# A change to a kernel

A Trainium2 kernel in raw Bass. Each change is traced through the code before it is run; then its result is given, and at the end why.

## The inputs

From the reference program:

~~~python
kernel_name = 'mk_flamingo_gated_d2_seqx_r8_3fdc34'
~~~

The reference program's inputs, by name, type and shape:

~~~text
x: float32 [4, 256, 256]
itok_BxS_13_99985: int32 [4, 256]
ctx_2048: float32 [4, 256, 256]
mask_BxSxS2_ff0: float32 [4, 256, 256]
g_xattn: float32 [2]
g_ffn: float32 [2]
L0_ffn_w_gate: float32 [1024, 256]
L0_ffn_w_up: float32 [1024, 256]
L0_ffn_w_down: float32 [256, 1024]
L1_xattn_wq: float32 [256, 256]
L1_xattn_bq: float32 [256]
L1_xattn_wk: float32 [256, 256]
L1_xattn_bk: float32 [256]
L1_xattn_wv: float32 [256, 256]
L1_xattn_bv: float32 [256]
L1_xattn_wo: float32 [256, 256]
L1_xattn_bo: float32 [256]
L1_ffn_positions: int32 [2, 128]
L1_ffn_ln1_w: float32 [256]
L1_ffn_ln2_w: float32 [256]
L1_ffn_q_w: float32 [3072, 256]
L1_ffn_kv_w: float32 [4160, 256]
L1_ffn_o_w: float32 [256, 2048]
L1_ffn_gate_w: float32 [16, 256]
L1_ffn_w1: float32 [16, 352, 256]
L1_ffn_w2: float32 [16, 256, 176]
L1_ffn_sh_gu_w: float32 [704, 256]
L1_ffn_sh_down_w: float32 [256, 352]
~~~

## The kernel

This version passes the check below. Parts that the changes do not touch are left out, as marked.

~~~python
import concourse.bass as bass
from concourse import mybir
from contextlib import ExitStack
P = 128
B, S, D = 4, 256, 256
T = B * S // P
TB = S // P
C = D // P
E0 = 4
VOCAB = 12500
F0 = 1024
FC = F0 // P
XH, XD = 16, 16
XG = 4
XA = XG * XD + XG
NH, HD, QHD = 16, 128, 192
# ... lines 17 to 19 left out
CH = -(-(E1 * I1 + SHI) // P)
LAST = E1 * I1 + SHI - (CH - 1) * P
# ... lines 22 to 24 left out
SCALE = float(QHD) ** -0.5
XSCALE, WSCALE, QSCALE, HSCALE = 2.0 ** 6, 2.0 ** 8, 2.0 ** 6, 2.0 ** 2
# ... lines 27 to 34 stand in the diff
    with ctx:
        def sb(name, shape, dt=f32):
            return ctx.enter_context(nc.sbuf_tensor(name, shape, dt))
        def sem(name):
            return ctx.enter_context(nc.semaphore(name))
        xs = sb("xs", [P, T, D])
        ctxT_sb = sb("ctxT_sb", [P, C, B * S])
        hid = sb("hid", [P, T, D])
        armK = sb("armK", [P, 16384])
# ... lines 44 to 51 stand in the diff
        thB = temps[:, 1024:2048].rearrange("p (j n) -> p j n", j=2)
        pB = temps[:, 2048:3072]
        qB = temps[:, 3072:3584].bitcast(bf16)
        qTB = temps[:, 3584:4096].bitcast(bf16).rearrange("p (c n) -> p c n", c=FC)
# ... lines 56 to 63 stand in the diff
        scores = armR[:, 0:8192].rearrange("p (r h s) -> p r h s", r=2, h=XH)
        vaug = armR[:, 8192:8192 + T * XH * XA].rearrange("p (t h a) -> p t h a", t=T, h=XH)
        probT = armR[:, 16896:20992].rearrange("p (h l n) -> p h l n", h=XH, l=TB)
        wraw = armR[:, 0:6144].rearrange("p (k n) -> p k n", k=3)
        xw = armR[:, 18944:20992].rearrange("p (k c n) -> p k c n", k=4, c=C)
# ... lines 69 to 72 left out
        SB = (4, 7)
# ... lines 74 to 103 left out
        qk = armW[:, 0:1024].bitcast(fp16).rearrange("p (r k n) -> p r k n", r=2, k=2)
        probD = armW[:, 1024:1792].rearrange("p (r n) -> p r n", r=2)
        probDT = armW[:, 1792:2560].rearrange("p (r n) -> p r n", r=2)
        thE = armW[:, 0:1024].rearrange("p (r n) -> p r n", r=2)
# ... lines 108 to 117 stand in the diff
        qb = sb("qb", [P, 2, D], bf16)
        qTb = sb("qTb", [P, 2, C, P], bf16)
        bqb, bvb, bob = sb("bqb", [P, D]), sb("bvb", [P, D]), sb("bob", [P, D])
        swb = sb("swb", [P, 4, P])
        xwb, xwT = (xw8[:, C * D * k:C * D * k + C * D].bitcast(bf16).rearrange("p (k c n) -> p k c n", k=2, c=C)
                    for k in range(2))
        gw = sb("gw", [P, C, E1])
        tok_i = sb("tok_i", [P, T], mybir.dt.int32)
        tok = sb("tok", [P, T])
        ge = sb("ge", [P, 3, T])
# ... lines 128 to 134 stand in the diff
                JOB[key] = len(JOB)
        ask(("A", 0), ("A", 1))
# ... lines 137 to 154 left out
        wsum, wsc, thr = sb("wsum", [P, 3]), sb("wsc", [P, 3]), sb("thr", [P, 6])
# ... lines 156 to 159 left out
        rdC = sb("rdC", [P, XH])
        mxD, nmD, rsD, riD = (sb(n, [P, 2, 2]) for n in ("mxD", "nmD", "rsD", "riD"))
        lg = sb("lg", [P, 2, 8, E1])
        lw = sb("lw", [P, 2, 3 * E1], bf16)
        wqo = hid[:, 0:4, :].rearrange("p (k c) n -> p k c n", k=2)
        diag = hid[:, 4:6, :].rearrange("p a (i n) -> p (a i) n", i=2)
# ... lines 166 to 180 stand in the diff
            sem("a_" + n) for n in "h hTp hTs z zsel th gu guTp guTs y x1".split())
        b_xq, b_xqTp, b_xqTs, b_gu, b_th, b_p, b_q, b_qTp, b_qTs, b_d, b_x2 = (
            sem("b_" + n) for n in "xq xqTp xqTs gu th p q qTp qTs d x2".split())
        (c_xq, c_xqTp, c_xqTs, c_qp, c_q, c_qTp, c_qTs, c_s, c_sm, c_nm, c_p, c_pTp, c_pTs, c_pv, c_pvs, c_oT, c_o,
         c_oqTp, c_oqTs, c_op, c_x3) = (
            sem("c_" + n) for n in "xq xqTp xqTs qp q qTp qTs s sm nm p pTp pTs pv pvs oT o oqTp oqTs op x3".split())
        (d_h, d_xn, d_vo, d_vofree, d_qkp, d_qs, d_s, d_sm, d_nm, d_e, d_p, d_pTp, d_pTs, d_a, d_as) = (
            sem("d_" + n) for n in "h xn vo vofree qkp qs s sm nm e p pTp pTs a as".split())
        (e_x2, e_x2Tp, e_x2Ts, e_lg, e_lgs, e_ex, e_w, e_wTp, e_wTs, e_gu, e_wb, e_th, e_gud, e_act, e_dn, e_acc, e_yT,
         e_yt, e_out, e_prod, e_hi) = (
            sem("e_" + n) for n in "x2 x2Tp x2Ts lg lgs ex w wTp wTs gu wb th gud act dn acc yT yt out prod hi".split())
        w_hi, w_lo, d_xT2, d_qh, d_ah, trib_ready, d_op, d_added = (sem(n) for n in "w_hi w_lo d_xT2 d_qh d_ah trib_ready d_op d_added".split())
# ... lines 193 to 226 left out
        def misc_plan():
            uses = [("Th", 0)]
            for i in range(FRONT):
                for kind, t in (("TxB", i - 1), ("TqB", i - 2), ("Tg", i), ("To", i - 5), ("Dn", i - 2), ("Toq", i - 5),
                                ("Th", i + 1), ("op", i - 5), ("TxC", i - 2), ("qp", i - 2), ("TqC", i - 2)):
                    if 0 <= t < T:
                        uses.append((kind, t))
            for n, use in enumerate(uses):
                MISC[use] = n
# ... lines 236 to 241 stand in the diff
        @block.sync
# ... lines 243 to 250 stand in the diff
            sp.dma_start(tri[:, :], tri_d).then_inc(ld["tri"], 16)
            for i in range(2):
                sp.dma_start(maskt[:, i, :], mask[i]).then_inc(ld_mask[i], 16)
# ... lines 254 to 260 stand in the diff
            sp.wait_ge(c_pv, XG * T)
            sp.dma_start(armR[:, 16896:20992], vwT).then_inc(ld["vw"], 16)
            sp.wait_ge(c_x3, T)
            sp.dma_start(armK[:, 9216:12288], owT[:, 0:3 * PIECE]).then_inc(ld["ow"], 16)
            sp.dma_start(sel, sel_d).then_inc(ld["sel"], 16)
            for k, (lo, hi) in enumerate(LOADS):
                if k == 1:
                    sp.wait_ge(w_lo, SPLIT["v", PIECES - 1] + 1)
                    sp.dma_start(raw_piece("o", PIECES - 1), owT[:, 3 * PIECE:4 * PIECE]).then_inc(ld["ow_last"], 16)
                    sp.wait_ge(w_lo, SPLIT["o", PIECES - 1] + 1)
                    sp.wait_ge(d_vo, VO["V", B - 1, NV - 1] + 1)
                if k == 2:
                    sp.wait_ge(d_a, B * NH)
                sp.dma_start(armR[:, place[lo]:place[lo] + WCH * (hi - lo)],
                             w_moe[:, WCH * lo:WCH * hi]).then_inc(ld_moe[k], 16)
            for t in range(T):
                sp.wait_ge(e_out, t + 1)
                sp.dma_start(out[:, t, :], xs[:, t, :]).then_inc(st_out, 16)
            sp.wait_ge(st_out, 16 * T)
        @block.gpsimd
        def _(pool):
# ... lines 282 to 308 stand in the diff
            def run(ins):
                steps[0] += 1
# ... lines 311 to 313 left out
            def step(ins):
                run(ins)
                settle()
            V = nc.vector
            def ln_stats(job, src, eps):
                job = JOB[job]
                step(V.bn_stats(st[:, :], src))
                step(V.bn_aggr(mv[:, job, :], st[:, :]))
                V.tensor_scalar(powin[:, job:job + 1], mv[:, job, 1:2], eps, None, ALU.add).then_inc(pow_in, 1)
            def ln_norm(job, src, dst):
# ... lines 324 to 331 stand in the diff
            dve.wait_ge(ld["tok"], 16)
            step(V.tensor_copy(tok[:, :], tok_i[:, :]))
            for e in range(1, E0):
                run(V.tensor_scalar(ge[:, e - 1, :], tok[:, :], float(e * (VOCAB // E0)), None, ALU.is_ge))
            settle()
            run(V.tensor_scalar(em[:, 0, :], ge[:, 0, :], -1.0, 1.0, ALU.mult, ALU.add))
            run(V.tensor_tensor(em[:, 1, :], ge[:, 0, :], ge[:, 1, :], ALU.subtract))
            run(V.tensor_tensor(em[:, 2, :], ge[:, 1, :], ge[:, 2, :], ALU.subtract))
            run(V.tensor_copy(em[:, 3, :], ge[:, 2, :]))
            settle()
# ... lines 342 to 355 stand in the diff
                dve.wait_ge(ld["wqo"], 32)
                rows4 = [wqo[:, k, c, :] for k in range(2) for c in range(C)]
                for i, w in enumerate(rows4):
# ... lines 359 to 362 left out
                for i, w in enumerate(rows4):
                    V.tensor_scalar(diag[:, i, :], ident[:, :], xwc[:, i, 1:2], None, ALU.mult).then_inc(diag_ready, 1)
                    run(V.tensor_scalar(w, w, xwc[:, i, 2:3], MAGIC, ALU.mult, ALU.add))
                settle()
                for i, w in enumerate(rows4):
# ... lines 368 to 374 stand in the diff
            def ternary(k):
                dst = (gub[:, 0, :, :], gub[:, 1, :, :], dnb[:, :, :])[k].rearrange("p c n -> p (c n)")
                step(V.tensor_scalar(dst, wraw[:, k, :], thr[:, 3 + k:4 + k], None, ALU.is_lt))
                V.scalar_tensor_tensor(dst, wraw[:, k, :], thr[:, k:k + 1], dst, ALU.is_gt,
# ... lines 379 to 386 stand in the diff
                    dve.wait_ge(a_hTp, t)
                ln_norm(("A", t), xs[:, t, :], hbuf[:, 0, :]).then_inc(a_h, 1)
# ... lines 389 to 401 left out
            def x1(t):
# ... lines 403 to 431 left out
            def b_quant(t):
# ... lines 433 to 443 left out
                V.tensor_scalar(qB, pB, MAGIC, None, ALU.subtract).then_inc(b_q, 1)
            def b_back(t):
                dve.wait_ge(b_d, t + 1)
                V.scalar_tensor_tensor(xs[:, t, :], bank[misc_bank("Dn", t)][:, 0:D], cb[:, t, 0:1], xs[:, t, :],
                                       ALU.mult, ALU.add).then_inc(b_x2, 1)
            def c_front(t):
# ... lines 450 to 452 left out
                if t >= 1:
                    dve.wait_ge(c_qTp, t)
# ... lines 455 to 459 left out
            def c_query(t):
                dve.wait_ge(c_qp, t + 1)
                dve.wait_ge(c_xq, t + 1)
# ... lines 463 to 469 stand in the diff
                    if t >= 2:
                        dve.wait_ge(c_pTp, T * (t - 1))
                dve.wait_ge(c_s, T * t + k + 1)
# ... lines 473 to 478 left out
                if k % 2 == 1:
                    dve.wait_ge(c_sm, XH * t + 2 * k + 2)
                    V.tensor_scalar(nmC[:, t % 2, 2 * k - 2:2 * k + 2], mxC[:, t % 2, 2 * k - 2:2 * k + 2], -1.0,
                                    None, ALU.mult).then_inc(c_nm, 1)
            def c_out(t):
# ... lines 484 to 492 left out
                quant_round(obuf, cc[:, t, 4:8], oq[:, :]).then_inc(c_o, 1)
            def c_back(t):
# ... lines 495 to 498 left out
                V.scalar_tensor_tensor(xs[:, t, :], obuf, tg[:, 1:2], xs[:, t, :], ALU.mult,
                                       ALU.add).then_inc(c_x3, 1)
            def d_stats(t):
                ln_stats(("D", t), xs[:, t, :], 1e-5)
            def d_square(t):
# ... lines 504 to 513 left out
                V.tensor_scalar(powin[:, j:j + 1], mv[:, j, 1:2], 1e-6, None, ALU.add).then_inc(pow_in, 1)
            def d_scale(t):
                j = JOB["R", t]
                dve.wait_ge(pow_out, j + 1)
                V.tensor_scalar(hbuf[:, t % TB, :], hid[:, t, :], rstd[:, j:j + 1], None, ALU.mult).then_inc(d_xn, 1)
            def vo_read(key):
# ... lines 520 to 525 left out
                if kind in "TX":
                    if n == 0:
                        dve.wait_ge(ld["ln"], 32)
# ... lines 529 to 533 left out
                    full, hi, lo = (a[:, :, P * t:P * t + P] for a in (ctxT_sb, xT2[:, 0], xT2[:, 1]))
                    step(V.tensor_scalar(hi, full, XSCALE, None, ALU.mult))
                    V.scalar_tensor_tensor(lo, full, XSCALE, hi, ALU.mult, ALU.subtract).then_inc(d_xT2, 1)
# ... lines 537 to 540 left out
                elif kind == "G":
                    L = lg[:, u, :, :]
                    step(V.tensor_reduce(L[:, 0, 8:9], bank[p][:, 0:E1], AX.X, ALU.max, negate=True))
                    V.tensor_scalar(L[:, 1, :], bank[p][:, 0:E1], L[:, 0, 8:9], None, ALU.add).then_inc(d_vofree, 1)
                else:
                    dve.wait_ge(e_w, t + 1)
                    dve.wait_ge(ld["sel"], 16)
                    dve.wait_ge(d_vo, n + 1)
                    V.tensor_copy(wTb[:, P * t:P * t + P], halfs(p)[0:3 * E1, 0:P]).then_inc(d_vofree, 1)
            def split_lo(kind, n):
                w = split_piece(kind, n)
                dve.wait_ge(w_hi, SPLIT[kind, n] + 1)
                V.scalar_tensor_tensor(w[:, 1, :], raw_piece(kind, n), WSCALE, w[:, 0, :], ALU.mult,
                                       ALU.subtract).then_inc(w_lo, 1)
            int8_weights()
            for i in range(FRONT):
                a, g, m, s, o = (0 <= i - n < T for n in (0, 1, 2, 3, 5))
                if a:
# ... lines 559 to 574 stand in the diff
                    for u in range(TB):
# ... lines 576 to 583 stand in the diff
                if i + 1 < T:
                    a_norm(i + 1)
# ... lines 586 to 588 left out
                    ternary(1)
                if a:
# ... lines 591 to 614 stand in the diff
                    b_quant(i - 1)
                if i == 1:
                    ternary(2)
# ... lines 618 to 623 stand in the diff
                    ln_stats(("A", i + 2), xs[:, i + 2, :], 1e-5)
                if i == FRONT - 3:
                    for stage in (d_stats, d_square, d_scale):
                        for u in range(TB):
                            stage(u)
# ... lines 629 to 643 left out
            def d_qk_lo(g):
                dve.wait_ge(d_qh, g + 1)
                V.scalar_tensor_tensor(qk[:, g % 2, 1, :], bank[g % 2][:, :], QSCALE / (XSCALE * WSCALE),
                                       qk[:, g % 2, 0, :], ALU.mult, ALU.subtract).then_inc(d_qs, 1)
            def d_attn_lo(g):
                dve.wait_ge(d_ah, g + 1)
                V.scalar_tensor_tensor(attnT[:, g % 2, 1, :], bank[5][:, 0:S], QSCALE, attnT[:, g % 2, 0, :],
                                       ALU.mult, ALU.subtract).then_inc(d_as, 1)
# ... lines 652 to 658 left out
            def e_square(t):
# ... lines 660 to 664 left out
                V.tensor_scalar(powin[:, j:j + 1], mv[:, j, 1:2], 1e-6, None, ALU.add).then_inc(pow_in, 1)
# ... lines 666 to 696 left out
            dve.wait_ge(ld["tri"], 16)
            V.tensor_copy(trib[:, :], tri[:, :]).then_inc(trib_ready, 1)
            G = B * NH
            for i in range(STEPS):
# ... lines 701 to 720 left out
                for u in range(TB):
                    before, after = TB * (b - 1) + u, TB * (b + 1) + u
# ... lines 723 to 730 left out
            for n in range(2 * CH):
                half, c = divmod(n, CH)
                r, rows = n % 2, P if c < CH - 1 else LAST
# ... lines 734 to 736 left out
                if c < ROUTED:
                    V.tensor_tensor(g, g, bank[2 * r + 1][0:rows, :], ALU.mult).then_inc(e_gud, 1)
                    dve.wait_ge(e_gud, n + 1)
                    dve.wait_ge(e_wb, half * ROUTED + c + 1)
# ... lines 741 to 755 left out
                V.tensor_tensor(actE[0:rows, r, 1, :], g, actE[0:rows, r, 0, :], ALU.subtract).then_inc(e_act, 1)
            for t in range(T):
                dve.wait_ge(e_yt, t + 1)
                step(V.scalar_tensor_tensor(hid[:, t, :], bank[t % 2][:, 0:D], YSCALE, hid[:, t, :], ALU.mult, ALU.add))
                V.scalar_tensor_tensor(xs[:, t, :], hid[:, t, :], tg[:, 3:4], xs[:, t, :], ALU.mult,
                                       ALU.add).then_inc(e_out, 1)
# ... lines 762 to 771 stand in the diff
            act.wait_ge(ld["gates"], 16)
            A.activation(tg[:, :], gcol[:, :], ACT.Tanh).then_inc(tg_ready, 1)
            def copy(dst, src, s):
                A.copy(dst, src).then_inc(s, 1)
# ... lines 776 to 780 left out
            def a_tanh(t):
# ... lines 782 to 784 left out
                A.activation(ubuf, zbuf, ACT.Tanh, scale=0.5).then_inc(a_th, 1)
# ... lines 786 to 795 left out
            def b_tanh(t, j):
# ... lines 797 to 801 left out
                A.activation(thB[:, j, :], bank[0][:, :], ACT.Tanh, scale=cb[:, t, 3:4]).then_inc(b_th, 1)
# ... lines 803 to 807 left out
            def c_xT(t):
# ... lines 809 to 811 left out
                copy(qTb[:, 1, :, :], halfs(misc_bank("TxC", t))[:, 0:D], c_xqTs)
            def c_qT(t):
# ... lines 814 to 820 stand in the diff
                    sc = scores[:, t % 2, h, :]
                    ins = A.activation(sc, sc, ACT.Exp, bias=nmC[:, t % 2, h:h + 1])
                ins.then_inc(c_p, 1)
            def c_pT(t, n):
                act.wait_ge(c_pTp, T * t + n + 1)
                if t >= 1:
                    act.wait_ge(c_pv, XG * (t - 1) + n // 2 + 1)
                copy(probT[:, 2 * n:2 * n + 2, :, :], bank[5][:, :], c_pTs)
            def c_oT_(t):
                act.wait_ge(c_pv, XG * (t + 1))
                if t >= 1:
                    act.wait_ge(c_oT, t)
                copy(oT_sb[:, :, :], bank[6][0:XA, :], c_pvs)
            def c_oqT(t):
                act.wait_ge(c_oqTp, t + 1)
# ... lines 836 to 848 stand in the diff
                    if k:
                        act.wait_ge(wabs_ready, k)
                    A.activation(armR[:, 6144:8192], wraw[:, k, :], ACT.Abs,
                                 accum_out=wsum[:, k:k + 1]).then_inc(wabs_ready, 1)
            def split_hi(kind, n):
                for k, (lo, hi) in enumerate(LOADS):
                    if (kind, n) == ("moe", lo):
                        act.wait_ge(ld_moe[k], 16)
                if kind in "kqv" and n == 0:
                    act.wait_ge(ld[kind + "w"], 16)
# ... lines 859 to 865 stand in the diff
                    act.wait_ge(d_vo, VO["V", B - 1, TB - 1] + 1)
                if SPLIT[kind, n]:
                    act.wait_ge(w_lo, SPLIT[kind, n])
# ... lines 869 to 875 stand in the diff
                    b_xT(i - 1)
                if a:
                    a_tanh(i)
                if i == 0:
                    magnitudes()
                if r:
# ... lines 882 to 893 stand in the diff
                    c_exp(i - 3, 0)
                if o:
                    c_oqT(i - 5)
                if r:
# ... lines 898 to 903 stand in the diff
                if m:
                    c_xT(i - 2)
# ... lines 906 to 929 left out
            def route_exp(b):
                for u in range(TB):
                    act.wait_ge(d_vofree, VO["G", b, u] + 1)
                    A.activation(lg[:, u, 1, :], lg[:, u, 1, :], ACT.Exp).then_inc(e_ex, 1)
            G = B * NH
            act.wait_ge(ternary_ready, 3)
            for i in range(STEPS):
                b, h = divmod(i, NH)
                if 4 <= i < G + 4:
# ... lines 939 to 942 left out
                    A.activation(attnT[:, g % 2, 0, :], bank[5][:, 0:S], ACT.Copy, scale=QSCALE).then_inc(d_ah, 1)
# ... lines 944 to 972 left out
            for n in range(2 * CH):
                half, c = divmod(n, CH)
                r, rows = n % 2, P if c < CH - 1 else LAST
# ... lines 976 to 984 left out
                if c < ROUTED:
                    act.wait_ge(e_prod, half * ROUTED + c + 1)
# ... lines 987 to 990 left out
                copy(actE[0:rows, r, 0, :], thE[0:rows, r, :], e_hi)
                if c == CH - 1:
                    act.wait_ge(e_dn, n + 1)
                    for k in range(C):
                        copy(ctxT_sb[:, k, 512 * half:512 * half + 512], bank[6 + k][:, :], e_yT)
        @block.tensor
# ... lines 997 to 1021 stand in the diff
                if n >= 2:
                    before, tile = MISC_USES[n - 2]
                    pe.wait_ge(READER[before], tile + 1)
                return misc_bank(kind, t)
            def transposes(p, src, n, identity, done):
                for c in range(n):
                    last = Tr(p[:, P * c:P * c + P], src[:, P * c:P * c + P], identity)
                last.then_inc(done, 1)
# ... lines 1030 to 1091 left out
            def c_project(t):
# ... lines 1093 to 1095 left out
                pe.wait_ge(swb_ready, 3)
                for i in range(C):
                    last = M(bank[p][:, 0:D], qTb[:, 1, i, :], xwT[:, 0, i, :], start=i == 0, stop=i == C - 1)
                last.then_inc(c_qp, 1)
# ... lines 1100 to 1115 stand in the diff
                pe.wait_ge(c_p, XG * t + n // 2 + 1)
                if m >= 1:
                    pe.wait_ge(c_pTs, m)
                for i in range(4):
                    h, l = 2 * n + i // 2, i % 2
                    last = Tr(bank[5][:, P * i:P * i + P], scores[:, t % 2, h, P * l:P * l + P], ident[:, :])
                last.then_inc(c_pTp, 1)
            def c_pv_(t, g):
                pe.wait_ge(c_pTs, T * t + 2 * g + 2)
                if t == 0 and g == 0:
                    pe.wait_ge(v_ready, XG * T)
# ... lines 1127 to 1150 left out
            def vo_make(key):
# ... lines 1152 to 1164 left out
                elif kind == "G":
                    pe.wait_ge(d_vofree, VO["X", b, u] + 1)
                    pe.wait_ge(ld["gw"], 16)
# ... lines 1168 to 1183 left out
            def d_qk(g):
# ... lines 1185 to 1193 left out
                for k, kind in enumerate("qk"):
                    for i in range(C):
                        for m, (w_, x_) in enumerate(PARTS):
                            last = M(bank[g % 2][:, S * k:S * k + S],
                                     split_piece(kind, q)[:, w_, 512 * i + HD * at:512 * i + HD * at + HD],
# ... lines 1199 to 1205 stand in the diff
                a, g, m, s, r, o = (0 <= i - n < T for n in range(6))
# ... lines 1207 to 1222 stand in the diff
                    b_tq(i - 2)
                unit(0)
# ... lines 1225 to 1232 left out
                if m:
                    b_down(i - 2)
# ... lines 1235 to 1241 stand in the diff
                            for n in range(C):
                                at = 512 * k + D * n + P * c
# ... lines 1244 to 1261 left out
                unit(4)
                if i == 1:
# ... lines 1264 to 1270 stand in the diff
                unit(5)
# ... lines 1272 to 1279 left out
            def d_score(g):
# ... lines 1281 to 1292 left out
                M(s[:, 2 * P:3 * P], identb[:, :], trib[:, :], start=False, stop=True).then_inc(d_s, 1)
# ... lines 1294 to 1309 left out
            def d_project(g):
# ... lines 1311 to 1315 left out
                if g == 0:
                    pe.wait_ge(c_sm, XH * T)
# ... lines 1318 to 1343 left out
            def e_down(n):
                half, c = divmod(n, CH)
                r, rows = n % 2, P if c < CH - 1 else LAST
                pe.wait_ge(e_act, n + 1)
                if n == 0:
                    pe.wait_ge(d_added, B)
# ... lines 1350 to 1357 left out
            for n in range(2 * CH):
                half, c = divmod(n, CH)
                r, rows = n % 2, P if c < CH - 1 else LAST
# ... lines 1361 to 1364 left out
                if n == 0:
                    pe.wait_ge(ld["sel"], 16)
# ... lines 1367 to 1398 left out
def kernel(**inputs):
# ... lines 1400 to 1403 left out
    def tiles(a):
        a = a.reshape(-1, P, a.shape[-1])
        return np.ascontiguousarray(a.transpose(1, 0, 2))
    def rows(v):
        return np.ascontiguousarray(np.broadcast_to(v.reshape(1, -1), (P, v.size)))
    def flat(a):
        return np.ascontiguousarray(a.reshape(P, -1))
    def pieces(w):
# ... lines 1412 to 1418 stand in the diff
    w1, w2 = g["L1_ffn_w1"], g["L1_ffn_w2"]
    sgu, sdn = g["L1_ffn_sh_gu_w"], g["L1_ffn_sh_down_w"]
    pad = np.zeros((CH * P - E1 * I1 - SHI, D), np.float32)
    up = np.concatenate([w1[:, I1:, :].reshape(-1, D), sgu[SHI:], pad])
    gate = np.concatenate([w1[:, :I1, :].reshape(-1, D), sgu[:SHI], pad])
    down = np.concatenate([w2.transpose(0, 2, 1).reshape(-1, D), sdn.T, pad])
# ... lines 1425 to 1428 left out
    qw = g["L1_ffn_q_w"].reshape(NH, QHD, D)[:, :HD, :].reshape(NH * HD, D)
    kv = g["L1_ffn_kv_w"]
    arrays = {
        "x": tiles(g["x"].reshape(-1, D)),
        "itok": np.ascontiguousarray(g["itok_BxS_13_99985"].reshape(T, P).T),
        "ctxT": tiles(g["ctx_2048"].reshape(-1, D).T),
        "mask": np.ascontiguousarray(g["mask_BxSxS2_ff0"].reshape(T, P, S)),
        "gates": rows(np.concatenate([g["g_xattn"], g["g_ffn"]])),
        "w_gate": flat(tiles(g["L0_ffn_w_gate"].T)),
# ... lines 1438 to 1448 stand in the diff
        "ln2c": np.ascontiguousarray(g["L1_ffn_ln2_w"].reshape(C, P).T),
        "qwT": pieces(qw),
        "kwT": pieces(kv[:NH * HD]),
        "vwT": pieces(kv[NH * HD:2 * NH * HD]),
# ... lines 1453 to 1459 stand in the diff
    for n, a in arrays.items():
        aps[n] = nc.dram_tensor("in_" + n, a.shape, mybir.dt.from_np(a.dtype), kind="ExternalInput").ap()
    aps["sel_d"] = aps["sel_d"].bitcast(mybir.dt.bfloat16)
    out = nc.dram_tensor("out_y", (P, T, D), mybir.dt.float32, kind="ExternalOutput").ap()
    flamingo(nc, out=out, **aps)
# ... lines 1465 to 1467 left out
~~~

## The check

Each version is built for the chip and then run in the instruction-level simulator with its race detector on. The run must end, and the outputs must be finite and agree with the reference within bounds. A version can fail by a data race, a semaphore race, a deadlock, NaN or inf, wrong values, a read of memory that it has not written, or a refusal by the build. The simulator fills memory that was never written with NaN and refuses most reads of bytes that still belong to an earlier tile.

## Change 1, to the kernel above

~~~diff
--- before.py
+++ after.py
@@ -27,8 +27,8 @@
 ASCALE = HSCALE / (WSCALE * XSCALE) ** 2
 YSCALE = 0.5 / (HSCALE * WSCALE)
 AHEAD = 4
-def flamingo(nc, x, itok, ctxT, mask, gates, w_gate, w_up, w_down, wq, wkT, wvT, wo, bq, bkc, bv, bo,
-             ln1c, ln2c, qwT, kwT, vwT, owT, gate_wT, w_moe, ident_d, tri_d, headmask_d, sel_d, out):
+def flamingo(nc, x, itok, ctxT, mask, gates, w_gate, w_up, w_down, wq, wkT, wvT, wo, bq, bk, bv, bo,
+             ln1c, ln2c, qwT, kwT, vwT, owT, gate_wT, w_moe, ident_d, tri_d, sel_d, out):
     f32, bf16, fp16 = mybir.dt.float32, mybir.dt.bfloat16, mybir.dt.float16
     ALU, ACT, AX = mybir.AluOpType, mybir.ActivationFunctionType, mybir.AxisListType
     ctx = ExitStack()
@@ -44,8 +44,10 @@
         armR = sb("armR", [P, 20992])
         armW = sb("armW", [P, 3072])
         xw8 = sb("xw8", [P, 4 * C * D // 2])
-        keysm = armK[:, 0:8192].rearrange("p (b c h s) -> p b c h s", b=2, c=C, h=8)
-        kraw = armK[:, 8192:10240].rearrange("p (c n) -> p c n", c=C)
+        keysT = armK[:, 0:8192].bitcast(fp16).rearrange("p (b k j n) -> p b k j n", b=B, k=XH // 2, j=2)
+        bkb = armK[:, 8192:8448]
+        stage = armK[:, 9216:10240].bitcast(fp16).rearrange("p (w n) -> p w n", w=2)
+        kstage, qstage = stage[:, 0, :], stage[:, 1, :]
         temps = armK[:, 10240:16384]
         zbuf, ubuf, gubuf = (temps[:, 256 * i:256 * i + 256] for i in range(3))
         obuf = temps[:, 768:1024]
@@ -56,8 +58,8 @@
         oT_sb = temps[0:XA, 4096:4608].rearrange("p (g n) -> p g n", g=XG)
         oq = temps[:, 4608:4736].bitcast(bf16)
         oqT = temps[:, 4736:4864].bitcast(bf16).rearrange("p (c n) -> p c n", c=C)
-        qTC = temps[:, 4864:5376].rearrange("p (r c n) -> p r c n", r=2, c=C)
-        guT = temps[:, 5376:5632].rearrange("p (c n) -> p c n", c=C)
+        qTC = temps[:, 4864:5888].bitcast(fp16).rearrange("p (r k n) -> p r k n", r=2, k=XH // 2)
+        guT = temps[:, 5888:6144].rearrange("p (c n) -> p c n", c=C)
         sel = armK[0:3 * E1, 14336:14336 + ROUTED * P // 2].bitcast(bf16)
         wTb = armK[0:3 * E1, 15744:15744 + T * P // 2].bitcast(bf16)
         xT2 = armK[:, 12288:14336].bitcast(fp16).rearrange("p (k c n) -> p k c n", k=2, c=C)
@@ -108,10 +110,10 @@
         actE = armW[:, 1024:2048].bitcast(fp16).rearrange("p (r k n) -> p r k n", r=2, k=2)
         ident = sb("ident", [P, P])
         identb = sb("identb", [P, P], bf16)
+        identh = sb("identh", [P, P], fp16)
         ones = sb("ones", [P, P])
         tri = sb("tri", [P, P])
         trib = sb("trib", [P, P], bf16)
-        headmask = sb("headmask", [P, 8])
         maskt = sb("maskt", [P, 2, S])
         hbuf = sb("hbuf", [P, 3, D])
         hT = sb("hT", [P, C, P])
@@ -128,7 +130,7 @@
         em = sb("em", [P, E0, T])
         ey = sb("ey", [P, E0, T])
         gcol, tg = sb("gcol", [P, 4]), sb("tg", [P, 4])
-        bk_sb, ln1_sb, ln2_sb = sb("bk_sb", [P, C]), sb("ln1_sb", [P, C]), sb("ln2_sb", [P, C])
+        ln1_sb, ln2_sb = sb("ln1_sb", [P, C]), sb("ln2_sb", [P, C])
         JOB = {}
         def ask(*keys):
             for key in keys:
@@ -166,15 +168,15 @@
         bank = [ctx.enter_context(nc.psum_tensor(f"bank{i}", [P, 512], f32)) for i in range(8)]
         def halfs(i):
             return bank[i][:, :].bitcast(bf16)
-        names = ("x0 x1 tok gates ctx wkv consts raw biases wqo cols tri ln gw sel qw kw vw ow ow_last").split()
+        names = ("x0 x1 tok gates ctx wkv consts raw biases wqo tri ln gw sel qw kw vw ow ow_last").split()
         ld = {n: sem("ld_" + n) for n in names}
         ld_mask = [sem(f"ld_mask{i}") for i in range(2)]
         ld_moe = [sem(f"ld_moe{i}") for i in range(len(LOADS))]
         st_out = sem("st_out")
         vec_step, pow_in, pow_out = sem("vec_step"), sem("pow_in"), sem("pow_out")
-        (identb_ready, tg_ready, ones_ready, vaug_zero, kproj, kraw_ready, keysm_ready, vproj, v_ready, wabs_ready,
+        (identb_ready, tg_ready, ones_ready, vaug_zero, kproj, keys_staged, keys_T, keysT_ready, stage_zero, keys_zero, vproj, v_ready, wabs_ready,
          wsum_ready, ternary_ready, xwb_ready, xwT_psum, xwT_ready, diag_ready, swb_psum, swb_ready) = (
-            sem(n) for n in ("identb_ready tg_ready ones_ready vaug_zero kproj kraw_ready keysm_ready vproj v_ready "
+            sem(n) for n in ("identb_ready tg_ready ones_ready vaug_zero kproj keys_staged keys_T keysT_ready stage_zero keys_zero vproj v_ready "
                              "wabs_ready wsum_ready ternary_ready xwb_ready xwT_psum xwT_ready diag_ready swb_psum "
                              "swb_ready").split())
         a_h, a_hTp, a_hTs, a_z, a_zsel, a_th, a_gu, a_guTp, a_guTs, a_y, a_x1 = (
@@ -236,6 +238,10 @@
             return uses
         FRONT = T + 5
         MISC_USES = misc_plan()
+        KV = {}
+        for i, tiles in ((1, range(0, 3)), (2, range(3, 6)), (3, range(6, 8))):
+            for k, item in enumerate([("K", t) for t in tiles] + [("V", t) for t in tiles]):
+                KV[i, k] = item
         def misc_bank(kind, t):
             return 2 + MISC[kind, t] % 2
         block = ctx.enter_context(nc.Block())
@@ -243,8 +249,8 @@
         def _(sp):
             sp.dma_start(xs[:, 0:2, :], x[:, 0:2, :]).then_inc(ld["x0"], 16)
             sp.dma_start(ctxT_sb[:, :, :], ctxT).then_inc(ld["ctx"], 16)
-            sp.dma_start(xw[:, 0:2, :, :], wkT).then_inc(ld["wkv"], 16)
-            sp.dma_start(xw[:, 2, :, :], wvT).then_inc(ld["wkv"], 16)
+            sp.dma_start(xw[:, 0, :, :], wkT).then_inc(ld["wkv"], 16)
+            sp.dma_start(xw[:, 1, :, :], wvT).then_inc(ld["wkv"], 16)
             for k, w in enumerate((w_gate, w_up, w_down)):
                 sp.dma_start(wraw[:, k, :], w).then_inc(ld["raw"], 16)
             sp.dma_start(xs[:, 2:T, :], x[:, 2:T, :]).then_inc(ld["x1"], 16)
@@ -254,7 +260,7 @@
             for t in range(2, T):
                 sp.wait_ge(c_sm, XH * (t - 1))
                 sp.dma_start(maskt[:, t % 2, :], mask[t]).then_inc(ld_mask[t % 2], 16)
-            sp.wait_ge(c_s, T * (T - TB))
+            sp.wait_ge(c_s, T * T // 2)
             sp.dma_start(armK[:, 0:4096], kwT).then_inc(ld["kw"], 16)
             sp.wait_ge(c_s, T * T)
             sp.dma_start(armK[:, 4096:8192], qwT).then_inc(ld["qw"], 16)
@@ -282,27 +288,17 @@
             nc.gpsimd.memset(nhalf[:, :], -0.5).then_inc(ones_ready, 1)
             nc.gpsimd.memset(ones[:, :], 1.0).then_inc(ones_ready, 1)
             pool.wait_ge(ones_ready, 2)
-            keys_at = {2: (0, 0), 3: (0, 1), 4: (1, 0), 5: (1, 1), JOB["C", 3]: (2, 0), JOB["B", 5]: (2, 1),
-                       JOB["C", 5]: (3, 0), JOB["B", 7]: (3, 1)}
+            nc.gpsimd.memset(armK[:, 9216:10240], 0.0).then_inc(stage_zero, 1)
             for k in range(JOBS):
                 pool.wait_ge(pow_in, k + 1)
                 nc.gpsimd.tensor_tensor(rstd[:, k:k + 1], powin[:, k:k + 1], nhalf[:, :], ALU.pow).then_inc(pow_out, 1)
                 if k == 1:
                     nc.gpsimd.memset(vaug[:, :, :, :], 0.0).then_inc(vaug_zero, 1)
+                    nc.gpsimd.memset(armK[:, 0:8192], 0.0).then_inc(keys_zero, 1)
                     pool.wait_ge(vaug_zero, 1)
                     for j in range(XG):
                         v = vaug.rearrange("p t (g j) a -> p t g j a", j=XG)[:, :, :, j, XG * XD + j:XG * XD + j + 1]
                         nc.gpsimd.memset(v, 1.0).then_inc(vaug_zero, 1)
-                if k in keys_at:
-                    b, c = keys_at[k]
-                    pool.wait_ge(kraw_ready, 2 * C)
-                    if k == 2:
-                        pool.wait_ge(ld["consts"], 32)
-                    if b >= 2:
-                        pool.wait_ge(c_s, T * TB * (b - 1))
-                    nc.gpsimd.tensor_tensor(
-                        keysm[:, b % 2, c, :, :], kraw[:, c, None, S * b:S * b + S].broadcast_to([P, 8, S]),
-                        headmask[:, :, None].broadcast_to([P, 8, S]), ALU.mult).then_inc(keysm_ready, 1)
         @block.vector
         def _(dve):
             steps = [0]
@@ -324,8 +320,9 @@
                 job = JOB[job]
                 dve.wait_ge(pow_out, job + 1)
                 return V.tensor_scalar(dst, src, mv[:, job, 0:1], rstd[:, job:job + 1], ALU.subtract, ALU.mult)
-            dve.wait_ge(ld["consts"], 32)
+            dve.wait_ge(ld["consts"], 16)
             V.tensor_copy(identb[:, :], ident[:, :]).then_inc(identb_ready, 1)
+            V.tensor_copy(identh[:, :], ident[:, :]).then_inc(identb_ready, 1)
             dve.wait_ge(ld["x0"], 16)
             ln_stats(("A", 0), xs[:, 0, :], 1e-5)
             ln_stats(("A", 1), xs[:, 1, :], 1e-5)
@@ -342,14 +339,28 @@
             dve.wait_ge(tg_ready, 1)
             step(V.tensor_scalar(ey[:, :, :], em[:, :, :], tg[:, 0:1], 0.5, ALU.mult, ALU.mult))
             ln_norm(("A", 0), xs[:, 0, :], hbuf[:, 0, :]).then_inc(a_h, 1)
+            def stacked(rows, stage, hi, lo):
+                rows = rows.rearrange("p (h d) -> p h d", d=XD)
+                s = stage.rearrange("p (h k d) -> p h k d", h=XH, d=XD)
+                step(V.tensor_copy(s[:, :, hi, :], rows[:, :, None, :].broadcast_to([P, XH, 2, XD])))
+                return V.tensor_tensor(s[:, :, lo, :], rows, s[:, :, 0, :], ALU.subtract)
+            def keys(t):
+                if t == 0:
+                    dve.wait_ge(ld["biases"], 64)
+                    dve.wait_ge(stage_zero, 1)
+                dve.wait_ge(kproj, t + 1)
+                step(V.tensor_tensor(obuf, bank[6][:, 0:D], bkb, ALU.add))
+                if t:
+                    dve.wait_ge(keys_T, t)
+                stacked(obuf, kstage, slice(0, 3, 2), 1).then_inc(keys_staged, 1)
             def values(t):
                 if t == 0:
                     dve.wait_ge(vaug_zero, 1 + XG)
-                    dve.wait_ge(ld["biases"], 48)
+                    dve.wait_ge(ld["biases"], 64)
                 dve.wait_ge(vproj, t + 1)
                 for j in range(XG):
                     o = vaug[:, t, :, :].rearrange("p (g j) a -> p g j a", j=XG)[:, :, j, XD * j:XD * j + XD]
-                    i0 = bank[6 + t % 2][:, 0:D].rearrange("p (g j d) -> p g j d", j=XG, d=XD)[:, :, j, :]
+                    i0 = bank[6][:, 0:D].rearrange("p (g j d) -> p g j d", j=XG, d=XD)[:, :, j, :]
                     i1 = bvb[:, :].rearrange("p (g j d) -> p g j d", j=XG, d=XD)[:, :, j, :]
                     V.tensor_tensor(o, i0, i1, ALU.add).then_inc(v_ready, 1)
             def int8_weights():
@@ -368,7 +379,7 @@
                     V.tensor_scalar(xwb[:, i // C, i % C, :], w, MAGIC, None, ALU.subtract).then_inc(xwb_ready, 1)
             def ternary_scales():
                 dve.wait_ge(wsum_ready, 1)
-                step(V.tensor_scalar(wsc[:, :], bank[5][:, 0:3], 1.0 / (F0 * D), 1e-5, ALU.mult, ALU.add))
+                step(V.tensor_scalar(wsc[:, :], bank[7][:, 0:3], 1.0 / (F0 * D), 1e-5, ALU.mult, ALU.add))
                 run(V.tensor_scalar(thr[:, 0:3], wsc[:, :], 0.5, None, ALU.mult))
                 run(V.tensor_scalar(thr[:, 3:6], wsc[:, :], -0.5, None, ALU.mult))
                 settle()
@@ -379,8 +390,8 @@
                                        ALU.subtract).then_inc(ternary_ready, 1)
             def int8_scales():
                 dve.wait_ge(swb_psum, 1)
-                V.tensor_scalar(swb[:, 0:2, :], bank[5][:, 0:256], 0.25, None, ALU.mult).then_inc(swb_ready, 1)
-                V.tensor_copy(swb[:, 2:4, :], bank[5][:, 256:512]).then_inc(swb_ready, 1)
+                V.tensor_scalar(swb[:, 0:2, :], bank[7][:, 0:256], 0.25, None, ALU.mult).then_inc(swb_ready, 1)
+                V.tensor_copy(swb[:, 2:4, :], bank[7][:, 256:512]).then_inc(swb_ready, 1)
                 V.tensor_scalar(bqb[:, :], bqb[:, :], 0.25, None, ALU.mult).then_inc(swb_ready, 1)
             def a_norm(t):
                 if t >= 1:
@@ -463,7 +474,10 @@
                 h = hbuf[:, 2, :]
                 step(V.scalar_tensor_tensor(h, bank[misc_bank("qp", t)][:, 0:D], cc[:, t, 1:2],
                                             swb[:, 0:2, :].rearrange("p a n -> p (a n)"), ALU.mult, ALU.mult))
-                V.tensor_tensor(h, h, bqb[:, :], ALU.add).then_inc(c_q, 1)
+                step(V.tensor_tensor(h, h, bqb[:, :], ALU.add))
+                if t >= 1:
+                    dve.wait_ge(c_qTp, t)
+                stacked(h, qstage, slice(0, 2), 2).then_inc(c_q, 1)
             def c_scores(t, k):
                 if k == 0:
                     dve.wait_ge(ld_mask[t % 2], 16 * (t // 2 + 1))
@@ -559,16 +573,16 @@
                     zsel(i)
                 if s:
                     c_scores(i - 3, 0)
-                if i in (1, 2):
-                    values(T // 2 * (i - 1) + 0)
+                if (i, 0) in KV:
+                    (keys if KV[i, 0][0] == "K" else values)(KV[i, 0][1])
                 if a:
                     a_gated(i)
                 if g:
                     b_hidden(i - 1, 0)
                 if s:
                     c_scores(i - 3, 1)
-                if i in (1, 2):
-                    values(T // 2 * (i - 1) + 1)
+                if (i, 1) in KV:
+                    (keys if KV[i, 1][0] == "K" else values)(KV[i, 1][1])
                 if o:
                     c_out(i - 5)
                 if i == FRONT - 1:
@@ -576,8 +590,8 @@
                         vo_read(("T", 0, u))
                 if s:
                     c_scores(i - 3, 2)
-                if i in (1, 2):
-                    values(T // 2 * (i - 1) + 2)
+                if (i, 2) in KV:
+                    (keys if KV[i, 2][0] == "K" else values)(KV[i, 2][1])
                 if m:
                     b_back(i - 2)
                     c_front(i - 2)
@@ -591,24 +605,30 @@
                     x1(i)
                 if s:
                     c_scores(i - 3, 3)
-                if i in (1, 2):
-                    values(T // 2 * (i - 1) + 3)
+                if (i, 3) in KV:
+                    (keys if KV[i, 3][0] == "K" else values)(KV[i, 3][1])
                 if o:
                     c_back(i - 5)
                 if g:
                     b_hidden(i - 1, 1)
                 if s:
                     c_scores(i - 3, 4)
+                if (i, 4) in KV:
+                    (keys if KV[i, 4][0] == "K" else values)(KV[i, 4][1])
                 if i in (FRONT - 4, FRONT - 3):
                     split_lo("k", 2 * (i - FRONT + 4))
                 if m:
                     c_query(i - 2)
                 if s:
                     c_scores(i - 3, 5)
+                if (i, 5) in KV:
+                    (keys if KV[i, 5][0] == "K" else values)(KV[i, 5][1])
                 if a:
                     b_front(i)
                 if s:
                     c_scores(i - 3, 6)
+                if (i, 6) in KV:
+                    (keys if KV[i, 6][0] == "K" else values)(KV[i, 6][1])
                 if i == 0:
                     dve.wait_ge(ld["x1"], 16)
                 if g:
@@ -618,6 +638,8 @@
                     int8_scales()
                 if s:
                     c_scores(i - 3, 7)
+                if (i, 7) in KV:
+                    (keys if KV[i, 7][0] == "K" else values)(KV[i, 7][1])
                 if i in (FRONT - 4, FRONT - 3):
                     split_lo("k", 2 * (i - FRONT + 4) + 1)
                 if i + 2 < T:
@@ -762,10 +784,10 @@
         @block.scalar
         def _(act):
             A = nc.scalar
-            for dst, src, n in ((ident[:, :], ident_d, "consts"), (headmask[:, :], headmask_d, "consts"),
-                                (gcol[:, :], gates, "gates"), (bk_sb[:, :], bkc, "cols"), (tok_i[:, :], itok, "tok"),
+            for dst, src, n in ((ident[:, :], ident_d, "consts"),
+                                (gcol[:, :], gates, "gates"), (tok_i[:, :], itok, "tok"),
                                 (hid[:, 0:2, :], wq, "wqo"), (hid[:, 2:4, :], wo, "wqo"),
-                                (gw[:, :, :], gate_wT, "gw"), (bvb[:, :], bv, "biases"), (bqb[:, :], bq, "biases"),
+                                (gw[:, :, :], gate_wT, "gw"), (bvb[:, :], bv, "biases"), (bqb[:, :], bq, "biases"), (bkb, bk, "biases"),
                                 (bob[:, :], bo, "biases"), (ln1_sb[:, :], ln1c, "ln"), (ln2_sb[:, :], ln2c, "ln"),
                                 ):
                 act.dma_start(dst, src).then_inc(ld[n], 16)
@@ -814,7 +836,7 @@
                 act.wait_ge(c_qTp, t + 1)
                 if t >= 2:
                     act.wait_ge(c_s, T * (t - 1))
-                copy(qTC[:, t % 2, :, :], bank[misc_bank("TqC", t)][:, 0:D], c_qTs)
+                copy(qTC[:, t % 2, :, :], bank[misc_bank("TqC", t)][:, :].bitcast(fp16), c_qTs)
             def c_exp(t, g):
                 act.wait_ge(c_nm, XG * t + g + 1)
                 for h in range(XG * g, XG * g + XG):
@@ -836,13 +858,14 @@
                 if t >= 1:
                     act.wait_ge(c_op, t)
                 copy(oqT[:, :, :], halfs(misc_bank("Toq", t))[:, 0:D], c_oqTs)
-            def keys():
-                act.wait_ge(ld["cols"], 16)
-                for k in range(2 * C):
-                    c, half = divmod(k, 2)
-                    act.wait_ge(kproj, k + 1)
-                    A.activation(kraw[:, c, 512 * half:512 * half + 512], bank[6 + k % 2][:, :], ACT.Identity,
-                                 bias=bk_sb[:, c:c + 1]).then_inc(kraw_ready, 1)
+            def keys(t):
+                act.wait_ge(keys_T, t + 1)
+                b, l = divmod(t, TB)
+                act.wait_ge(keys_zero, 1)
+                for j in range(2):
+                    rows = slice(64 * j, 64 * j + 64)
+                    copy(keysT[rows, b, :, j, P * l:P * l + P],
+                         bank[5][rows, :].bitcast(fp16).rearrange("p (k n) -> p k n", k=XH // 2), keysT_ready)
             def magnitudes():
                 act.wait_ge(ld["raw"], 48)
                 for k in range(3):
@@ -859,7 +882,7 @@
                 if kind == "o":
                     act.wait_ge(ld["ow_last" if n == PIECES - 1 else "ow"], 16)
                 if (kind, n) == ("k", 0):
-                    act.wait_ge(keysm_ready, C * B)
+                    act.wait_ge(keys_staged, T)
                 if (kind, n) == ("v", 0):
                     act.wait_ge(c_op, T)
                 if (kind, n) == ("moe", 0):
@@ -869,7 +892,6 @@
                 A.activation(split_piece(kind, n)[:, 0, :], raw_piece(kind, n), ACT.Copy,
                              scale=WSCALE).then_inc(w_hi, 1)
             a_hT(0)
-            keys()
             for i in range(FRONT):
                 a, g, m, s, r, o = (0 <= i - n < T for n in range(6))
                 if g:
@@ -882,12 +904,16 @@
                     c_pT(i - 4, 0)
                 if g:
                     b_tanh(i - 1, 0)
+                if KV.get((i, 0), "V")[0] == "K":
+                    keys(KV[i, 0][1])
                 if m:
                     b_qT(i - 2)
                 if r:
                     c_pT(i - 4, 1)
                 if a:
                     a_guT(i)
+                if KV.get((i, 1), "V")[0] == "K":
+                    keys(KV[i, 1][1])
                 if r:
                     c_pT(i - 4, 2)
                 if s:
@@ -898,6 +924,8 @@
                     c_pT(i - 4, 3)
                 if i + 1 < T:
                     a_hT(i + 1)
+                if KV.get((i, 2), "V")[0] == "K":
+                    keys(KV[i, 2][1])
                 if i == 1:
                     act.wait_ge(xwT_psum, 1)
                     copy(xwT.rearrange("p k c n -> p (k c n)"), halfs(4)[:, 0:1024], xwT_ready)
@@ -997,25 +1025,26 @@
         def _(pe):
             M = nc.tensor.matmul
             Tr = nc.tensor.transpose
-            def keys():
-                pe.wait_ge(ld["wkv"], 32)
-                for k in range(2 * C):
-                    c, half = divmod(k, 2)
-                    if k >= 2:
-                        pe.wait_ge(kraw_ready, k - 1)
-                    for i in range(C):
-                        last = M(bank[6 + k % 2][:, :], xw[:, 0, i, P * c:P * c + P],
-                                 ctxT_sb[:, i, 512 * half:512 * half + 512], start=i == 0, stop=i == C - 1)
-                    last.then_inc(kproj, 1)
-            def values(t):
-                if t < 2:
-                    pe.wait_ge(kraw_ready, 3 + t)
+            def key_value(item):
+                n = list(KV.values()).index(item)
+                if n == 0:
+                    pe.wait_ge(ld["wkv"], 32)
                 else:
-                    pe.wait_ge(v_ready, XG * (t - 1))
+                    before, tile = list(KV.values())[n - 1]
+                    if before == "K":
+                        pe.wait_ge(keys_staged, tile + 1)
+                    else:
+                        pe.wait_ge(v_ready, XG * (tile + 1))
+                kind, t = item
                 for i in range(C):
-                    last = M(bank[6 + t % 2][:, 0:D], ctxT_sb[:, i, P * t:P * t + P], xw[:, 2, i, :],
+                    last = M(bank[6][:, 0:D], ctxT_sb[:, i, P * t:P * t + P], xw[:, 0 if kind == "K" else 1, i, :],
                              start=i == 0, stop=i == C - 1)
-                last.then_inc(vproj, 1)
+                last.then_inc(kproj if kind == "K" else vproj, 1)
+            def keys_transposed(t):
+                pe.wait_ge(keys_staged, t + 1)
+                if t:
+                    pe.wait_ge(keysT_ready, 2 * t)
+                transposes(bank[5][:, :].bitcast(fp16), kstage, XH // 2, identh[:, :], keys_T)
             PARTS = ((0, 0), (0, 1), (1, 0))
             def misc(kind, t):
                 n = MISC[kind, t]
@@ -1100,16 +1129,15 @@
             def c_tq(t):
                 p = misc("TqC", t)
                 pe.wait_ge(c_q, t + 1)
-                transposes(bank[p], hbuf[:, 2, :], C, ident[:, :], c_qTp)
+                transposes(bank[p][:, :].bitcast(fp16), qstage, XH // 2, identh[:, :], c_qTp)
             def c_score(t, k):
-                c, pair = divmod(k, 4)
                 n = T * t + k
                 if k == 0:
                     pe.wait_ge(c_qTs, t + 1)
-                    pe.wait_ge(keysm_ready, C * (t // TB + 1))
+                    pe.wait_ge(keysT_ready, 2 * TB * (t // TB + 1))
                 if n >= 2:
                     pe.wait_ge(c_sm, 2 * (n - 1))
-                M(bank[SB[k % 2]][:, :], qTC[:, t % 2, c, :], keysm[:, t // TB % 2, c, 2 * pair:2 * pair + 2, :],
+                M(bank[SB[k % 2]][:, :], qTC[:, t % 2, k, :], keysT[:, t // TB, k, :, :],
                   start=True, stop=True).then_inc(c_s, 1)
             def c_tp(t, n):
                 m = T * t + n
@@ -1199,7 +1227,7 @@
                                      xT2[:, x_, i, S * b:S * b + S], start=i == 0 and m == 0,
                                      stop=i == C - 1 and m == 2)
                 last.then_inc(d_qkp, 1)
-            pe.wait_ge(identb_ready, 1)
+            pe.wait_ge(identb_ready, 2)
             a_th_(0)
             pe.wait_ge(ld["ctx"], 16)
             for i in range(FRONT):
@@ -1207,16 +1235,16 @@
                 def unit(k):
                     if s:
                         c_score(i - 3, k)
-                    if i in (1, 2) and k < T // 2:
-                        values(T // 2 * (i - 1) + k)
+                    if KV.get((i, k - 1), "V")[0] == "K":
+                        keys_transposed(KV[i, k - 1][1])
+                    if (i, k) in KV:
+                        key_value(KV[i, k])
                     if r:
                         if k in (2, 4, 6):
                             c_pv_(i - 4, k // 2 - 1)
                         c_tp(i - 4, k)
                 if a:
                     a_zz(i)
-                if i == 0:
-                    keys()
                 if g:
                     b_tx(i - 1)
                 if m:
@@ -1235,7 +1263,7 @@
                 if i == 0:
                     pe.wait_ge(wabs_ready, 3)
                     pe.wait_ge(ones_ready, 2)
-                    M(bank[5][:, 0:3], ones[:, :], wsum[:, :], start=True, stop=True).then_inc(wsum_ready, 1)
+                    M(bank[7][:, 0:3], ones[:, :], wsum[:, :], start=True, stop=True).then_inc(wsum_ready, 1)
                     pe.wait_ge(xwb_ready, 4)
                     for k in range(2):
                         for c in range(C):
@@ -1264,7 +1292,7 @@
                     pe.wait_ge(diag_ready, 4)
                     pe.wait_ge(ternary_ready, 1)
                     for n in range(4):
-                        last = M(bank[5][:, P * n:P * n + P], ones[:, :], diag[:, n, :], start=True, stop=True)
+                        last = M(bank[7][:, P * n:P * n + P], ones[:, :], diag[:, n, :], start=True, stop=True)
                     last.then_inc(swb_psum, 1)
                 if m:
                     c_project(i - 2)
@@ -1412,7 +1440,6 @@
         return flat(w.reshape(4, -1, C, P).transpose(3, 0, 2, 1))
     eye = np.eye(P, dtype=np.float32)
     tri = np.where(np.tril(np.ones((P, P), bool)), 0.0, -1e9 / SCALE * QSCALE ** 2).astype(np.float32)
-    heads = (np.arange(P)[:, None] // XD == np.arange(8)[None, :]).astype(np.float32)
     expert = np.arange(ROUTED * P) // I1
     sel = np.where(expert[None, :] == (np.arange(3 * E1) % E1)[:, None],
                    np.float32(ASCALE).view(np.uint32) >> 16, 0).astype(np.uint16)
@@ -1438,11 +1465,11 @@
         "w_up": flat(tiles(g["L0_ffn_w_up"].T)),
         "w_down": flat(tiles(g["L0_ffn_w_down"].T)),
         "wq": tiles(g["L1_xattn_wq"]),
-        "wkT": np.ascontiguousarray(np.stack([tiles(g["L1_xattn_wk"].T)] * 2, axis=1)),
+        "wkT": tiles(g["L1_xattn_wk"].T),
         "wvT": tiles(g["L1_xattn_wv"].T),
         "wo": tiles(g["L1_xattn_wo"]),
         "bq": rows(g["L1_xattn_bq"]),
-        "bkc": np.ascontiguousarray(g["L1_xattn_bk"].reshape(C, P).T),
+        "bk": rows(g["L1_xattn_bk"]),
         "bv": rows(g["L1_xattn_bv"]),
         "bo": rows(g["L1_xattn_bo"]),
         "ln1c": np.ascontiguousarray(g["L1_ffn_ln1_w"].reshape(C, P).T),
@@ -1453,7 +1480,7 @@
         "owT": flat(tiles(g["L1_ffn_o_w"].T)),
         "gate_wT": tiles(g["L1_ffn_gate_w"].T),
         "w_moe": moe.reshape(P, -1),
-        "ident_d": eye, "tri_d": tri, "headmask_d": heads, "sel_d": sel,
+        "ident_d": eye, "tri_d": tri, "sel_d": sel,
     }
     nc = bacc.Bacc("TRN2", target_bir_lowering=False, num_devices=1)
     aps = {}
~~~

### Trace

1. Hunks in order.
- Signature: `bkc` becomes `bk`; `headmask_d` goes.
- `keysT` (fp16, `armK` 0:8192), `bkb` (8192:8448), `kstage` (9216:9728), `qstage` (9728:10240) replace `keysm`, `kraw`.
- `qTC` becomes fp16 in `temps` 4864:5888; `guT` moves to 5888:6144.
- `identh` added; `headmask`, `bk_sb`, `ld["cols"]` removed.
- New semaphores `keys_staged`, `keys_T`, `keysT_ready`, `stage_zero`, `keys_zero`.
- `KV`: i=1 holds K0,K1,K2,V0,V1,V2; i=2 K3-5,V3-5; i=3 K6,K7,V6,V7.
- `wkT`, `wvT` go to `xw` slots 0, 1; the `kwT` load waits `c_s >= 32`.
- Pool: two memsets added, the key-masking block removed.
- DVE: `consts` 16, `identh` copy, `stacked`, `keys`, `values` on bank 6 only; scales from bank 7; `c_query` stages into `qstage`; KV calls in the loop.
- ACT: `bk` load on `biases`; fp16 `qTC` copy; new `keys` out of bank 5; `split_hi` waits `keys_staged`.
- PE: `key_value` (bank 6), `keys_transposed` (bank 5), fp16 `c_tq`, new `c_score` operands, `identb_ready` 2, two matmul groups moved to bank 7.
- Host arrays follow.

2. Shapes and counts. T=8, TB=2. `keysT`: 4·8·2·256 = 16384 fp16 = 8192 words. `qTC`: 2·8·128 = 2048 fp16 = 1024 words. `temps` ends at 6144. Eight fp16 transposes of 128 columns fill 1024 fp16, one bank, in aligned even runs. `biases` has four loads, 64; `consts` one, 16; `wkv` two, 32. `keysT_ready` rises by 2 per tile, so batch b needs 4(b+1), as written. All agree.

3. The `kwT` load into `armK[:, 0:4096]`. It used to wait `T * (T - TB)` = 48 and now waits 32. Each batch of `keysT` takes 2048 words, so 0:4096 holds batches 0 and 1, read by scores of tiles 0..3: 32 matmuls. ACT's writes there precede those matmuls through `keysT_ready`. `qwT` over batches 2, 3 waits 64. The smaller count is right.

4. Staging area. `keys(0)` waits `stage_zero`; `c_query` comes later on DVE, after `step` calls that settle. `kstage` rewrite waits `keys_T >= t`; `qstage` rewrite waits `c_qTp >= t`. Slot 3 of each head stays zero. The `owT` load over 9216:12288 waits `c_x3 >= T`, downstream of all scores. ACT waits `keys_zero` before writing `keysT`. No gap here.

5. Arithmetic. Keys stack (hi, lo, hi, 0), queries (hi, hi, lo, 0): the 64 rows give hi·hi + hi·lo + lo·hi. Transpose c holds heads 2c, 2c+1 in rows 0:64 and 64:128, copied into j=0 and j=1 with the other half zero, so bank column block j is head 2k+j, matching the old head order 8c+2·pair. Values should hold.

6. Bank 5 among keys. `keys_transposed(t)` waits `keysT_ready >= 2t`, both ACT copies of the previous tile. The last, K7, runs at i=3, `unit(2)`. `c_tp` first writes bank 5 at i=4 with m=0 and waits only `c_p`. Is ACT's copy of K7 finished? `c_tp(0,0)` needs `c_p >= 1` from `c_exp(0,0)`; ACT's order at i=3 is keys(K6), keys(K7), then `c_exp(0,0)`, whose increment comes later on the same FIFO queue. Ordered.

7. Bank 7, which `SB = (4, 7)` also gives to scores. The `wsum` matmul is at i=0, `swb` at i=1, guarded by `ternary_ready >= 1`. `c_score(0,1)` writes bank 7 at i=3 after `c_qTs >= 1`, downstream of `c_project(0)`, which waits `swb_ready >= 3`, the end of `int8_scales`. That chain closes it.

8. Bank 6 between items. Each `key_value` waits for the reader of the item before: `keys_staged` comes after the stepped bank read, `v_ready >= 4(tile+1)` after all four reads. V7 is written at i=3 `unit(3)`; `c_pv_(0,0)` waits `v_ready >= 32`. Safe. The first item, K0, waits `ld["wkv"]`, and `ld["ctx"]` precedes the loop.

9. `obuf` is a new scratch for `keys`, in i=1..3. `c_out` first uses it at i=5. Rewriting it at the next tile follows the `stacked` subtract on DVE, which has `then_inc` but no settle. For t ≥ 1, `kproj >= t+1` implies PE passed the wait of the previous item: `keys_staged >= t` directly for K1, K2, K4, K5, K7; for K3, K6 through V items that followed such a wait. Ordered.

10. `xw` lifetime. `xw` = `armR` 18944:20992, slots of 512 words, inside `probT` (16896:20992). The last read of `xw` is V7 at PE i=3; ACT writes `probT` from i=4 after `c_pTp`, from later PE transposes; matmuls complete in program order per the Trainium skill, "TensorE: Matmul & The Clock Gate". `vaug` (8192:16896) does not touch `xw`. `scores` first written at i=3 lie in 0:8192. Fine.

11. Deadlock, i=1. PE `unit(0)`: K0 matmul. DVE `keys(0)` at slot 0 after `zsel(1)`. PE `unit(1)`: transpose K0, needs `keys_staged` 1; then K1. ACT `keys(K0)` sits before `a_guT(1)` and waits `keys_T >= 1`, that is PE reaching `unit(1)`. If PE between `unit(0)` and `unit(1)` needed `a_guT(1)`, the two would lock; lines 1225-1232 are left out. DVE slot 1 follows `b_hidden(0,0)`, needing `b_tanh(0,0)`, which ACT issues before `keys`. `unit(2)` transposes K1 and needs `keysT_ready >= 2`; ACT `keys(K1)` follows `a_guT(1)` and precedes `a_hT(2)`. `unit(3)` transposes K2; ACT `keys(K2)` follows `a_hT(2)`. These places mirror `c_pT(·,0)`, `c_pT(·,1)`, `c_pT(·,3)`, but `keys(K0)` waits on `unit(1)` where `c_pT(·,0)` waits on `unit(0)`; `c_pT(·,1)` waits on `unit(1)` before `a_guT`, separated only by `b_qT(i-2)`. So the question is whether PE needs `b_qT(i-2)` before `unit(1)`. At i=2, `b_down(0)` appears in lines 1233-1234, after `unit(0)`, and consumes the `b_qT` copy; whether `unit(1)` lies in 1225-1232, before it, is not printed. Likewise `keys(K1)` waits `unit(2)` ahead of `c_pT(·,2)`, a matching place; `keys(K2)` waits `unit(3)` after `c_pT(·,3)`, also matching. Only slot 0 is earlier than its analogue.

12. i=3. `unit(1)`: `c_score(0,1)`, transpose K6. `c_score(0,0)` needs `keysT_ready >= 4`, met at i=1; tile 2 at i=5 needs 8, tile 6 needs 16, all reached by i=3. DVE slot 4 `values(4)` at i=2 precedes `c_query(0)`; PE `unit(4)` precedes `c_project`, and `unit(5)` waits `v_ready` from slot 4, not `c_query`. DVE slot 5 follows `c_query`, which needs `c_project`, before `unit(5)`. No cycle.

13. Removed Pool block. It carried waits on `kraw_ready`, `consts`, `c_s`; nothing remaining on Pool reads those buffers. `split_hi("k",0)` now waits `keys_staged >= 8`, the end of `bkb` and `kstage` writes by DVE; its destination is left out, and the last transpose of `kstage` precedes ACT's own `keys(7)` through `keys_T`. `qstage` was formerly part of `kraw` and is now live until `c_tq(7)` at i=9. The k split runs at i=9, 10 (`FRONT - 4`). If its destination or scratch lies in 8192:10240, which the old `keysm_ready` wait protected as `kraw`, it may overlap `qstage`; `split_piece` is left out. `ld["kw"]` gives `c_s >= 32`, nothing on `c_tq(7)`.

14. Weighing. No printed line shows a certain fault. Two risks rest on unseen lines: a cycle at ACT `keys` slot 0 against `b_down`, and a k-split write over `qstage`. The old wait on the readers of `kraw` indicates the split destination reuses part of 8192:10240; `bkb` and `kstage` are covered, and the layout leaving 8448:9216 free does not settle the rest. The riskiest printed access is the `kwT` load over `keysT`, closed by `sp.wait_ge(c_s, T * T // 2)`. On the printed lines the forecast is a pass.

Verdict before the run: it passes the check (chance of passing: 50 in 100).

### Result

The version passed the check.

## Why change 1 passed

A near version failed with a data race:

~~~text
PsumBankConflict: PSUM bank conflict (core 0): PE WRITE(bank4) and the earlier PE WRITE(bank4) both use PSUM bank 4, partitions 0-31, and nothing orders them: the earlier instruction is PE instruction #186 and engine PE is only synchronized with PE instructions through #171. PSUM collision: two Tensor Engine matmuls from different row tiles (stationary operands at SBUF partitions 0 and 64, tiling mode 64x128) write the same PSUM bank quadrant (partitions 0-127 and 0-127) without ordering. The PE array runs different row tiles of one tiling mode concurrently; on trn2 this is NRT error 1004 (PSUM_COLLISION) at 4 or more fp32 columns per matmul and silently wrong sums at 1-2 columns.
[cut]
~~~

From that version to this one (the hunks that bear on the fault; 3 others are left out):

~~~diff
--- before.py
+++ after.py
@@ -45,5 +45,5 @@
         armW = sb("armW", [P, 3072])
         xw8 = sb("xw8", [P, 4 * C * D // 2])
-        keysT = armK[:, 4096:8192].bitcast(fp16).rearrange("p (b k n) -> p b k n", b=B, k=XH // 2)
+        keysT = armK[:, 0:8192].bitcast(fp16).rearrange("p (b k j n) -> p b k j n", b=B, k=XH // 2, j=2)
         bkb = armK[:, 8192:8448]
         stage = armK[:, 9216:10240].bitcast(fp16).rearrange("p (w n) -> p w n", w=2)
@@ -294,4 +295,5 @@
                 if k == 1:
                     nc.gpsimd.memset(vaug[:, :, :, :], 0.0).then_inc(vaug_zero, 1)
+                    nc.gpsimd.memset(armK[:, 0:8192], 0.0).then_inc(keys_zero, 1)
                     pool.wait_ge(vaug_zero, 1)
                     for j in range(XG):
@@ -860,5 +862,9 @@
                 act.wait_ge(keys_T, t + 1)
                 b, l = divmod(t, TB)
-                copy(keysT[:, b, :, P * l:P * l + P], bank[5][:, :].bitcast(fp16), keysT_ready)
+                act.wait_ge(keys_zero, 1)
+                for j in range(2):
+                    rows = slice(64 * j, 64 * j + 64)
+                    copy(keysT[rows, b, :, j, P * l:P * l + P],
+                         bank[5][rows, :].bitcast(fp16).rearrange("p (k n) -> p k n", k=XH // 2), keysT_ready)
             def magnitudes():
                 act.wait_ge(ld["raw"], 48)
@@ -1129,12 +1135,9 @@
                 if k == 0:
                     pe.wait_ge(c_qTs, t + 1)
-                    pe.wait_ge(keysT_ready, TB * (t // TB + 1))
+                    pe.wait_ge(keysT_ready, 2 * TB * (t // TB + 1))
                 if n >= 2:
                     pe.wait_ge(c_sm, 2 * (n - 1))
-                for j in range(2):
-                    rows = slice(64 * j, 64 * j + 64)
-                    last = M(bank[SB[k % 2]][:, S * j:S * j + S], qTC[rows, t % 2, k, :], keysT[rows, t // TB, k, :],
-                             start=True, stop=True)
-                last.then_inc(c_s, 1)
+                M(bank[SB[k % 2]][:, :], qTC[:, t % 2, k, :], keysT[:, t // TB, k, :, :],
+                  start=True, stop=True).then_inc(c_s, 1)
             def c_tp(t, n):
                 m = T * t + n
~~~

The weak place is `c_score`. After the fp16 stacking, one transpose holds head 2k in rows 0:64 and head 2k+1 in rows 64:128.

The near version multiplied the halves separately, `qTC[rows, t % 2, k, :]` with `rows = slice(64 * j, 64 * j + 64)`, both into `bank[SB[k % 2]]`. The message reports two unordered PE writes to bank 4 from stationary operands at partitions 0 and 64. `SB` starts with 4, no other printed matmul takes a stationary operand from partition 64, and a later `c_score` on the same bank first waits on `c_sm`, so the pair is j=0 and j=1 of one `c_score`. The rule comes from the message, and the Trainium skill, "PSUM — Partial Sum Buffer", agrees: different row tiles may not write one bank at once, even in disjoint columns, and software must order them.

This version issues one matmul over all 128 rows, `M(bank[SB[k % 2]][:, :], qTC[:, t % 2, k, :], keysT[:, t // TB, k, :, :], start=True, stop=True)`, with 2·256 = 512 columns, so no second row tile exists. The heads stay apart because `keysT` has the `j=2` axis. Pool zeroes `armK[:, 0:8192]`, and ACT, behind `act.wait_ge(keys_zero, 1)`, fills only rows 64j:64j+64 of block j. The two copies per tile are covered by `keysT_ready >= 2 * TB * (t // TB + 1)`. On a chip: not run.

The trace in hindsight. Step 5 came closest: it showed the zero halves separate the heads, but never asked whether `c_score` writes one bank from two row tiles. Step 14 therefore ranked the `kwT` load as riskiest and missed the PSUM collision risk.

Step 13 is false in "the end of `bkb` and `kstage` writes by DVE": `bkb` is written by the `bk` load and DVE only reads it. The counts in steps 2, 3 (32), 8, 9 and 12 (4, 8, 16) recount correctly.

Steps 11 and 13 rested on left-out lines. The run settles both in the simulator: no cycle between ACT `keys` and `b_down`, and no race of the k split with `qstage`.

To carry over. When a change packs two heads into partitions 0:64 and 64:128 of a matmul operand, check whether the halves are multiplied separately into one PSUM bank. Matmuls from different row tiles of one tiling mode must not write the same PSUM bank quadrant without ordering; a single 128-row matmul against a zero-padded operand has no such pair, provided the zeroing is waited on.
